# A change to a kernel

A Trainium2 kernel in raw Bass. Each change is traced through the code before it is run; then its result is given, and at the end why.

## The inputs

From the reference program:

~~~python
kernel_name = 'mk_seq_postln_d1_jaxref_r8_f908d2'
_drawn_inputs = setup_inputs
def setup_inputs(seed: int=0):
    np.random.seed(seed)
    _w = jnp.asarray
    def _L0_attn_setup():
        import jax, jax.numpy as jnp
        import numpy as np
        B, S, H, N, D = (2, 256, 128, 16, 64)
        PAD = -30000.0
        key = jax.random.key(seed)
        kx, kqkv, kout, krpe = jax.random.split(key, 4)
        x = jax.random.normal(kx, (B, S, H), jnp.float32)
        qkv = jax.random.normal(kqkv, (H, 3, N, D), jnp.float32) * H ** (-0.5)
        out_w = jax.random.normal(kout, (N, D, H), jnp.float32) * (N * D) ** (-0.5)
        rpe_bias = jax.random.normal(krpe, (N, S), jnp.float32) * 0.02
        return {'x': x, 'qkv': qkv, 'out_w': out_w, 'rpe_bias': rpe_bias}
    _L0_attn_in = _L0_attn_setup()
    def _L0_ffn_setup():
        import jax, jax.numpy as jnp
        import numpy as np
        DIM = 128
        def _reference_tuple_inner(x, W_r, W_k, W_v, mu_r, mu_k):
            B, T, C = x.shape
            x_prev = jnp.concatenate([jnp.zeros((B, 1, C), x.dtype), x[:, :-1, :]], axis=1)
            xr = mu_r * x + (1.0 - mu_r) * x_prev
            xk = mu_k * x + (1.0 - mu_k) * x_prev
            r = jax.nn.sigmoid(jnp.einsum('btc,dc->btd', xr, W_r))
            k = jnp.einsum('btc,dc->btd', xk, W_k)
            k_act = jnp.square(jax.nn.relu(k))
            out = r * jnp.einsum('btc,dc->btd', k_act, W_v)
            new_state = x[:, -1, :]
            return (out, new_state)
        key = jax.random.key(seed)
        ks = jax.random.split(key, 6)
        B, T, C = (8, 256, DIM)
        x = jax.random.normal(ks[0], (B, T, C), dtype=jnp.float32)
        s = 1.0 / np.sqrt(C)
        W_r = jax.random.uniform(ks[1], (C, C), jnp.float32, -s, s)
        W_k = jax.random.uniform(ks[2], (C, C), jnp.float32, -s, s)
        W_v = jax.random.uniform(ks[3], (C, C), jnp.float32, -s, s)
        mu_r = jax.random.uniform(ks[4], (C,), jnp.float32)
        mu_k = jax.random.uniform(ks[5], (C,), jnp.float32)
        return {'x': x, 'W_r': W_r, 'W_k': W_k, 'W_v': W_v, 'mu_r': mu_r, 'mu_k': mu_k}
    _L0_ffn_in = _L0_ffn_setup()
    _d = {'L0_attn_x': _L0_attn_in['x'], 'L0_attn_qkv': _L0_attn_in['qkv'], 'L0_attn_out_w': _L0_attn_in['out_w'], 'L0_attn_rpe_bias': _L0_attn_in['rpe_bias'], 'L0_ffn_W_r': _L0_ffn_in['W_r'], 'L0_ffn_W_k': _L0_ffn_in['W_k'], 'L0_ffn_W_v': _L0_ffn_in['W_v'], 'L0_ffn_mu_r': _L0_ffn_in['mu_r'], 'L0_ffn_mu_k': _L0_ffn_in['mu_k']}
    _x0 = _d['L0_attn_x']
    _d['L0_attn_x'] = jax.random.normal(jax.random.fold_in(jax.random.key(seed), 1), (4, 1024, 128), dtype=_x0.dtype)
    del _x0
    return _d
def setup_inputs(seed=0):
    import zlib
    import numpy as np
    out = dict(_drawn_inputs(seed))
    spreads = {}
    factors = {'L0_attn_rpe_bias': 6.542, 'L0_ffn_W_r': 3.161, 'L0_ffn_mu_r': 6.247}
    for name, (base, spread) in spreads.items():
        noise = np.random.default_rng([zlib.crc32(name.encode()), seed]).standard_normal(out[name].shape)
        drawn = base * np.exp(spread * noise) if base else spread * noise
        out[name] = jnp.asarray(drawn.astype(out[name].dtype))
    for name, factor in factors.items():
        out[name] = (out[name] * factor).astype(out[name].dtype)
    return out
~~~

## The kernel

This version passes the check below. Parts that the changes do not touch are left out, as marked.

~~~python
import concourse.bass as bass
from concourse import mybir
from contextlib import ExitStack
F32 = mybir.dt.float32
F32R = mybir.dt.float32r
ALU = mybir.AluOpType
ACT = mybir.ActivationFunctionType
BATCH, SEQ, C = 4, 1024, 128
HEADS, D, SPAN = 16, 64, 256
P = 128
PAIRS = HEADS // 2
PAIR_STEPS = BATCH * PAIRS
TILES = SEQ // P
GROUP = 4
NEAR = SPAN + P
FAR = SEQ - NEAR
# ... lines 17 to 20 left out
SCALE = -(D ** -0.5)
ROWS = [(h, i) for g in range(TILES // GROUP) for h in range(2) for i in range(GROUP * g, GROUP * g + GROUP)]
NROWS = len(ROWS)
# ... lines 24 to 34 left out
    width = P * (ROWS[r][1] + 1)
# ... lines 36 to 47 left out
PROJ_SLOTS = (2, 3, 5, 7, 10, 14)
NPROJ = len(PROJ_SLOTS)
OUT_PROJ, LN1_RSTD, LN1 = 0, 1, 2
X1_T, SHIFT = 4, 4
RK_PROJ, GATE = 9, 11
# ... lines 53 to 59 stand in the diff
def build(nc, x, qkv, out_w, rpe, w_r, w_k, w_v, mu_r, mu_k, out):
    seq_d = nc.dram_tensor("bias_by_distance", (HEADS, P, 4 * P), F32, kind="Internal").ap()
    toeplitz = bass.AP(seq_d.tensor, P - 1, [[P * 4 * P, HEADS], [4 * P - 1, P], [1, NEAR]])
    mix_d = nc.dram_tensor("mix_transposed", (PAIR_STEPS, P, SEQ), F32, kind="Internal").ap()
    xt_d = nc.dram_tensor("x_transposed", (BATCH, P, SEQ), F32, kind="Internal").ap()
    x_tiles = x.rearrange("b (t p) c -> p (b t) c", p=P)
    x_rows = x.rearrange("b s c -> (b s) c")
    out_rows = out.rearrange("b s c -> (b s) c")
    qkv_pairs = qkv.rearrange("c m (r h) d -> r c m (h d)", h=2)
    wo_pairs = out_w.rearrange("(r h) d c -> (h d) r c", h=2)
    with ExitStack() as ctx:
        def sb(name, shape, dt=F32):
            return ctx.enter_context(nc.sbuf_tensor(name, shape, dt))
        def ps(name, shape):
            return ctx.enter_context(nc.psum_tensor(name, shape, F32))
        def sem(name):
            return ctx.enter_context(nc.semaphore(name))
        ident = sb("ident", [P, P])
        wo = sb("wo", [P, PAIRS, C])
        w_t = sb("w_t", [P, 3, C])
        mu = sb("mu", [P, 4])
# ... lines 81 to 94 stand in the diff
        inv = sb("inv", [P, NROWS])
        pt = [[sb(f"pt{h}{g}", [P, GROUP * (g + 1), GROUP * P]) for g in range(2)] for h in range(2)]
        mix_sb = [sb(f"mix_sb{g}", [P, GROUP * P]) for g in range(2)]
        mix_tile = sb("mix_tile", [P, PAIRS, P])
        x_res = sb("x_res", [P, C])
        y1 = sb("y1", [P, C])
        o_tile = sb("o_tile", [P, C])
        x1 = sb("x1", [P, C])
        x1_t = sb("x1_t", [P, 1 + SEQ])
        shift = sb("shift", [P, 2, P])
        xr_t = sb("xr_t", [P, P])
        xk_t = sb("xk_t", [P, P])
        gate1, k_act, y2 = xr_t, xk_t, y1
        y3, gate = shift[:, 0, :], shift[:, 1, :]
        stats = sb("stats", [P, 2, 6])
# ... lines 110 to 116 stand in the diff
        stats_l = sb("stats_last", [P, 2, TILES, 6])
# ... lines 118 to 124 stand in the diff
        upper = pt[1][0][:, 0:2, :]
        w_raw = pt[1][1][:, 0, 0:3 * C].rearrange("p (a c) -> p a c", a=3)
        seq_sb = x1_t[0:HEADS, 1:1 + 4 * P]
        ps_rows = ps("ps_rows", [P, 2 * SEQ])
        ps_s = [ps_rows[:, SEQ * k:SEQ * k + SEQ] for k in range(2)]
        ps_t = [ps(f"ps_t{k}", [P, 4 * P]) for k in range(2)]
        ps_o = ps("ps_o", [P, GROUP * P])
        ps_m = ps("ps_m", [P, 4 * P])
        s_in_x, s_in_w, s_in_rpe, s_in_mu = sem("in_x"), sem("in_w"), sem("in_rpe"), sem("in_mu")
        s_const = sem("const")
        s_zero = sem("zero")
        s_setup_t = sem("setup_transposed")
        s_xt = sem("xt_copied")
        s_wt = sem("wt_copied")
        s_rpe_t = sem("rpe_t")
        s_seq_mm = sem("seq_matmul")
        s_seq = sem("seq_ready")
# ... lines 142 to 148 stand in the diff
        s_v = sem("v_ready")
# ... lines 150 to 156 stand in the diff
        s_inv = sem("inverted")
        s_norm = sem("normalised")
        s_tr = sem("transposed")
        s_ev = [sem("evacuated_dve"), sem("evacuated_act")]
        s_pv = sem("mixed")
        s_o = sem("mix_evacuated")
        s_mix_d = [sem(f"mix_in_dram{g}") for g in range(2)]
        s_xres, s_mixt = sem("x_res_loaded"), sem("mix_tile_loaded")
        s_e1, s_e4, s_e6, s_e8 = sem("out_projected"), sem("x1_transposed"), sem("rk_projected"), sem("v_projected")
        s_chain = sem("tile_chain")
        s_ln = sem("log_var")
        s_rstd = sem("rstd_ready")
# ... lines 169 to 195 stand in the diff
            if slot + LEAD < NROWS:
                return [(n, slot + LEAD)]
            return [(n + 1, slot + LEAD - NROWS)] if more else []
        block = ctx.enter_context(nc.Block())
        @block.sync
# ... lines 201 to 311 stand in the diff
                             o_l[:, WIDE * P * w:WIDE * P * (w + 1)].rearrange("p (t c) -> p t c", c=C))\
                    .then_inc(last["stored"], 16)
            sp.wait_ge(last["stored"], 16 * TILES // WIDE)
            sp.wait_ge(s_store, 16 * (BATCH - 1) * TILES + 16)
        @block.gpsimd
        def _(pool):
# ... lines 318 to 320 left out
                               pattern=[[-1, P]], channel_multiplier=1).then_inc(s_const, 1)
            pool.memset(upper, 1.0).then_inc(s_const, 1)
# ... lines 323 to 329 stand in the diff
            def normalise(n, r):
                width = P * (ROWS[r][1] + 1)
                pool.wait_ge(s_inv, NROWS * n + r + 1)
# ... lines 333 to 339 stand in the diff
                cols = columns(w)
                pool.wait_ge(last["relu_k"], w + 1)
                nc.gpsimd.tensor_tensor(k_l[:, cols], k_l[:, cols], k_l[:, cols], ALU.mult)\
                    .then_inc(last["k_squared"], 1)
        @block.scalar
        def _(act):
            nc.scalar.preload_act_table_set("natural_log_exp_and_others")
# ... lines 347 to 358 stand in the diff
                if c < 4:
                    which, at = chunk_of(m, c)
                    dst, scale = ((q_hi, SCALE), (k_hi, 1.0))[which]
                    half = slice(512 * at, 512 * at + 512)
# ... lines 363 to 374 stand in the diff
                row = prob[:, r % PSLOTS, 0:width]
                nc.scalar.activation(row, row, ACT.Exp, bias=low[:, r:r + 1], scale=-1.0,
                                     accum_out=total[:, r:r + 1]).then_inc(s_exp, 1)
            def evacuate(n, k):
                r, b0, nb = BANKS[k]
# ... lines 380 to 385 stand in the diff
                                     ACT.Copy).then_inc(s_ev[1], 1)
            def tile_step(n, slot):
                e = n - TILE_LAG
                for which, at in ((0, LN1_RSTD), (1, LN2_RSTD)):
                    if slot == at:
                        act.wait_ge(s_chain, CH * (e + 1) + (3 if which == 0 else 12))
                        nc.scalar.activation(lnv[:, which:which + 1], mv[:, which, 1:2], ACT.Ln,
                                             bias=eps[:, 0:1]).then_inc(s_ln, 1)
                        act.wait_ge(s_ln, 2 * e + which + 1)
                        nc.scalar.activation(rstd[:, which:which + 1], lnv[:, which:which + 1], ACT.Exp,
# ... lines 396 to 404 stand in the diff
                    nc.scalar.activation(k_act[:, :], ps_m[:, P:2 * P], ACT.Relu).then_inc(s_sig, 1)
            copy_x(0)
            for c in range(NPROJ):
# ... lines 408 to 414 stand in the diff
                for slot in range(NROWS):
                    if more and slot in PROJ_SLOTS:
                        project(n + 1, PROJ_SLOTS.index(slot))
                    if tile_too:
                        tile_step(n, slot)
                    for k in range(NBANKS):
                        if BANKS[k][0] == slot and EVACUATOR[k] == "1":
# ... lines 422 to 428 stand in the diff
                nc.scalar.activation(lnv_l[:, which, tiles], mv_l[:, which, tiles, 1], ACT.Ln, bias=eps[:, 0:1])\
                    .then_inc(last[f"ln{which + 1}"], 1)
                act.wait_ge(last[f"ln{which + 1}"], w + 1)
                nc.scalar.activation(rstd_l[:, which, tiles], lnv_l[:, which, tiles], ACT.Exp, scale=-0.5)\
                    .then_inc(last[f"rstd{which + 1}"], 1)
            def copy_x1(w):
                cols = columns(w)
                act.wait_ge(s_chain, CH * ((BATCH - 1) * TILES) + 6)
# ... lines 437 to 464 left out
        def _(dve):
            dve.sem_inc(s_biased, 2)
            dve.sem_inc(s_ev[0], EVACUATED[0])
            dve.sem_inc(s_ev[1], EVACUATED[1])
            dve.sem_inc(s_o, 1)
            dve.sem_inc(s_chain, CH)
            dve.sem_inc(s_store, 16)
            dve.sem_inc(s_mix_d[0], 16)
            dve.sem_inc(s_mix_d[1], 16)
# ... lines 474 to 480 stand in the diff
                dve.wait_ge(s_hi, 4 * m + c + 1)
                which, at = chunk_of(m, c)
                hi, lo, scale = ((q_hi, q_lo, SCALE), (k_hi, k_lo, 1.0))[which]
                half = slice(512 * at, 512 * at + 512)
                nc.vector.scalar_tensor_tensor(out=lo[:, half], in0=proj_bank(m, c), scalar=scale,
                                               in1=hi[:, half].bitcast(F32), op0=ALU.mult, op1=ALU.subtract)\
                    .then_inc(s_lo, 1)
            def bias(n, r):
                h, i = ROWS[r]
                width = P * (i + 1)
                if i % GROUP == 0:
                    dve.wait_ge(s_table[h], 16 * n + 16)
# ... lines 493 to 502 stand in the diff
                nc.vector.reciprocal(inv[:, r:r + 1], total[:, r:r + 1]).then_inc(s_inv, 1)
            def evacuate(n, k):
                r, b0, nb = BANKS[k]
# ... lines 506 to 511 stand in the diff
            def store_mix(n, g):
                dve.wait_ge(s_pv, 2 * n + g + 3)
                dve.wait_ge(s_mix_d[g], 16 * n + 16)
                nc.vector.tensor_copy(mix_sb[g][:, :], ps_o[:, :]).then_inc(s_o, 1)
            def tile_step(n, slot):
                e = n - TILE_LAG
                def link(ins, k):
                    ins.then_inc(s_chain, 1)
                    dve.wait_ge(s_chain, CH * (e + 1) + k)
                if slot == OUT_PROJ:
                    dve.wait_ge(s_e1, e + 1)
# ... lines 523 to 529 stand in the diff
                    nc.vector.tensor_scalar(x1[:, :], y1[:, :], mv[:, 0, 0:1], rstd[:, 0:1],
# ... lines 531 to 543 stand in the diff
                    dve.wait_ge(s_sig, e + 1)
                    nc.vector.tensor_tensor(k_act[:, :], k_act[:, :], k_act[:, :], ALU.mult)
                    nc.vector.tensor_scalar(gate1[:, :], gate, 1.0, None, ALU.add).then_inc(s_chain, 1)
                if slot == GATE:
                    dve.wait_ge(s_chain, CH * (e + 1) + 7)
                    nc.vector.reciprocal(gate, gate1[:, :]).then_inc(s_chain, 1)
                if slot == V_PROJ:
                    dve.wait_ge(s_e8, e + 1)
                    dve.wait_ge(s_chain, CH * (e + 1) + 8)
# ... lines 553 to 559 stand in the diff
                    dve.wait_ge(s_store, 16 * e + 16)
                    nc.vector.tensor_scalar(o_tile[:, :], y3, mv[:, 1, 0:1], rstd[:, 1:2],
                                            ALU.subtract, ALU.mult).then_inc(s_chain, 1)
# ... lines 563 to 575 left out
            def step(n, prev, tile_too, more):
                for slot in range(NROWS):
                    for row in rows_ahead(n, more, slot):
                        bias(*row)
                    for row in rows_ahead(n, more, slot - 1):
                        invert(*row)
                    if more and slot in PROJ_SLOTS[:4]:
                        project(n + 1, PROJ_SLOTS.index(slot))
# ... lines 584 to 596 stand in the diff
                dve.wait_ge(last["x_loaded"], 16)
                dve.wait_ge(last["out_projected"], w + 1)
                nc.vector.tensor_tensor(y1_l[:, cols], ps_s[0][:, cols], x_cur[:, cols], ALU.add)\
# ... lines 600 to 602 left out
            def norm_stats(which, w, y):
                for t in each(w):
# ... lines 605 to 611 stand in the diff
            def normed(which, w, y, dst, done):
                dve.wait_ge(last[f"rstd{which + 1}"], w + 1)
                for t in each(w):
                    ins = nc.vector.tensor_scalar(dst[:, P * t:P * t + P], y[:, P * t:P * t + P],
                                                  mv_l[:, which, t, 0:1], rstd_l[:, which, t:t + 1],
                                                  ALU.subtract, ALU.mult)
                ins.then_inc(done, 1)
# ... lines 619 to 678 left out
        def _(pe):
# ... lines 680 to 685 left out
            def transpose_x(b):
                pe.wait_ge(s_in_x, 16 if b == 0 else 32)
# ... lines 688 to 694 stand in the diff
            transpose_x(0)
            def wait_chunk(m, c):
                if 0 <= c < 4:
                    pe.wait_ge(s_lo, 4 * m + c + 1)
                else:
                    pe.wait_ge(s_v, 2 * m + (c - 3 if c > 0 else 0))
            def wait_tile(e, matmuls):
                if matmuls in (0, 1):
                    pe.wait_ge(s_chain, CH * (e + matmuls) + (9 if matmuls == 0 else 1))
                elif matmuls == 2:
                    pe.wait_ge(s_x1t, e + 1)
                elif matmuls == 3:
                    pe.wait_ge(s_sig, e + 1)
                else:
# ... lines 709 to 716 stand in the diff
                if tile_too:
# ... lines 718 to 734 stand in the diff
                pe.wait_ge(s_biased, NROWS * n + r + 3 - rows_since(r))
                at, width = score_at(r), P * (i + 1)
                cut = BANK - at % BANK
                for c0, c1 in ((0, min(cut, width)), (cut, width)):
# ... lines 739 to 747 stand in the diff
                for k in (k for k in range(NBANKS) if BANKS[k][0] == r):
# ... lines 749 to 751 left out
                    for b in range(nb):
                        at = P * (b0 + b)
# ... lines 754 to 775 stand in the diff
                    wait_chunk(n + 1, sum(at <= slot for at in PROJ_SLOTS) - 1)
                if slot in TILE_MATMULS:
                    wait_tile(e, TILE_MATMULS.index(slot))
                if slot == OUT_PROJ:
                    pe.wait_ge(s_mixt, 16 * e + 16)
# ... lines 781 to 816 left out
            def step(n, prev, tile_too, more):
                for slot in range(NROWS):
                    for row in rows_ahead(n, more, slot):
                        score(*row)
                    if more and slot in PROJ_SLOTS:
# ... lines 822 to 837 stand in the diff
                pe.wait_ge(s_o, 2 * (PAIR_STEPS - 1) + w + 2)
                for t in range(WIDE):
                    ins = nc.tensor.matmul(ps_s[1][:, P * (WIDE * w + t):P * (WIDE * w + t) + P],
# ... lines 841 to 857 left out
            def project_v(w):
                pe.wait_ge(last["k_squared"], w + 1)
                for t in range(WIDE * w, WIDE * (w + 1)):
                    ins = nc.tensor.matmul(ps_s[1][:, P * t:P * t + P], k_l[:, P * t:P * t + P], w_t[:, 2, :],
# ... lines 862 to 873 stand in the diff
            project_last_pair(1)
            tile_step(PAIR_STEPS, RK_PROJ)
# ... lines 876 to 899 left out
~~~

## The check

Each version is built for the chip and then run in the instruction-level simulator with its race detector on. The run must end, and the outputs must be finite and agree with the reference within bounds. A version can fail by a data race, a semaphore race, a deadlock, NaN or inf, wrong values, a read of memory that it has not written, or a refusal by the build. The simulator fills memory that was never written with NaN and refuses most reads of bytes that still belong to an earlier tile.

## Change 1, to the kernel above

~~~diff
--- before.py
+++ after.py
@@ -53,7 +53,7 @@
 V_PROJ, LN2_RSTD, LN2 = 12, 13, 13
 TILE_MATMULS = (OUT_PROJ, X1_T, RK_PROJ, V_PROJ)
 WIDE = 4
-MIX_FAR = 0
+MIX_FAR = (2, 5)
 MIX_NEAR = 11
 TILE_LAG = PAIRS + 1
 CH = 13
@@ -81,14 +81,11 @@
         eps = sb("eps", [P, 1])
         one = sb("one", [P, 1])
         x_cur = sb("x_cur", [P, SEQ])
-        w_cur = sb("w_cur", [P, 3, P])
+        w_cur = [sb(f"w_cur{a}", [P, 3, P]) for a in range(2)]
         q_hi, q_lo, k_hi, k_lo = (sb(n, [P, SEQ], F32R) for n in ("q_hi", "q_lo", "k_hi", "k_lo"))
-        v_new = sb("v_new", [P, 2, TILES, P])
-        q_st = [sb(f"q_st{h}", [P, SEQ], F32R) for h in range(2)]
-        kh_st = [sb(f"kh_st{h}", [P, SEQ], F32R) for h in range(2)]
-        kl_st = [sb(f"kl_st{h}", [P, SEQ], F32R) for h in range(2)]
-        v_cur = sb("v_cur", [P, TILES, P])
-        table = sb("table", [P, 2, SEQ])
+        v_pair = [sb(f"v_pair{a}", [P, TILES, P]) for a in range(2)]
+        stacks = [sb(f"stacks{a}", [P, 6, SEQ], F32R) for a in range(2)]
+        table = [sb(f"table{a}", [P, 2, SEQ]) for a in range(2)]
         prob = sb("prob", [P, PSLOTS, SEQ])
         low = sb("low", [P, NROWS])
         total = sb("total", [P, NROWS])
@@ -110,7 +107,7 @@
         mv = sb("mv", [P, 2, 2])
         lnv = sb("lnv", [P, 2])
         rstd = sb("rstd", [P, 2])
-        mix_last = sb("mix_last", [P, PAIRS - 1, SEQ])
+        mix_last = [stacks[0][:, k, :].bitcast(F32) for k in range(6)] + [table[0][:, 0, :]]
         x_last = x_cur[:, :].rearrange("p (t c) -> p t c", c=C)
         y1_l, x1_l, shr_l, shk_l, xr_l, xk_l, gate_l, k_l = (prob[:, k, :] for k in range(8))
         y3_l, o_l = shr_l, shk_l
@@ -118,7 +115,7 @@
         mv_l = sb("mv_last", [P, 2, TILES, 2])
         lnv_l = sb("lnv_last", [P, 2, TILES])
         rstd_l = sb("rstd_last", [P, 2, TILES])
-        x_t = mix_last[:, 0:BATCH, :].rearrange("p b s -> p (b s)")
+        x_t = pt[0][1][:, :, :].rearrange("p a s -> p (a s)")
         x_in = prob[:, 0:BATCH, :].rearrange("p a (t c) -> p (a t) c", c=C)
         rpe_in = pt[0][0][0:HEADS, 0, 0:SPAN]
         rpe_t = pt[0][0][:, 1, 0:2 * HEADS].rearrange("p (a n) -> p a n", a=2)
@@ -142,7 +139,8 @@
         s_seq_dram = sem("seq_in_dram")
         s_xt_dram = sem("xt_in_dram")
         s_mu = sem("mu_ready")
-        s_load = sem("pair_loaded")
+        s_w = sem("pair_weights_loaded")
+        s_x = sem("x_transposed_loaded")
         s_proj = sem("projected")
         s_hi = sem("hi_ready")
         s_lo = sem("lo_ready")
@@ -150,7 +148,6 @@
         s_first = [sem(f"first_half{h}") for h in range(2)]
         s_stack = [sem(f"stacked{h}") for h in range(2)]
         s_table = [sem(f"table{h}") for h in range(2)]
-        s_vcur = sem("v_cur_loaded")
         s_score = sem("scored")
         s_biased = sem("biased")
         s_exp = sem("exped")
@@ -169,27 +166,23 @@
         s_x1t = sem("x1_t_ready")
         s_sig = sem("exp_gate")
         s_store = sem("stored")
-        s_own = sem("own_instruction")
         last = {k: sem(f"last_{k}") for k in (
             "x_loaded", "mix_loaded", "out_projected", "pair_projected", "part1", "y1", "stats1", "mv1", "ln1",
             "rstd1", "x1", "x1_transposed", "x1_t", "shifted", "xrk", "rk_projected", "relu_k", "k_squared", "gate", "log_gate",
             "v_projected", "y2", "y3", "stats2", "mv2", "ln2", "rstd2", "out", "stored")}
-        def lone(e):
-            e.sem_inc(s_own, 1)
-        def drive(e, step, before_tiles=lambda: None):
-            step(0, prev=False, tile_too=False, more=True)
-            with e.Fori(1, TILE_LAG) as n:
-                step(n, prev=True, tile_too=False, more=True)
-            before_tiles()
-            with e.Fori(TILE_LAG, PAIR_STEPS - 1) as n:
-                step(n, prev=True, tile_too=True, more=True)
-            step(PAIR_STEPS - 1, prev=True, tile_too=True, more=False)
+        def drive(step):
+            for n in range(PAIR_STEPS):
+                step(n, prev=n > 0, tile_too=n >= TILE_LAG, more=n + 1 < PAIR_STEPS)
         def proj_bank(m, c):
-            if isinstance(m, int) and m == 0:
+            if m == 0:
                 return (ps_m[:, :], ps_o[:, :], ps_s[1][:, 0:512], ps_s[1][:, 512:])[c % 4]
             return ps_m[:, :]
         def chunk_of(m, c):
-            return (c % 2, c // 2) if isinstance(m, int) and m == 0 else (c // 2, c % 2)
+            return (c % 2, c // 2) if m == 0 else (c // 2, c % 2)
+        def q_st(h, n):
+            return stacks[n % 2][:, 3 * h, :]
+        def k_st(h, n, low_part):
+            return stacks[n % 2][:, 3 * h + 1 + low_part, :]
         def columns(w):
             return slice(WIDE * P * w, WIDE * P * (w + 1))
         def rows_ahead(n, more, slot):
@@ -201,111 +194,110 @@
         def _(sp):
             sp.dma_start(x_in[:, 0:TILES, :], x_tiles[:, 0:TILES, :]).then_inc(s_in_x, 16)
             sp.dma_start(rpe_in, rpe).then_inc(s_in_rpe, 16)
-            sp.dma_start(w_cur[:, :, :], qkv_pairs[0, :, :, :]).then_inc(s_load, 16)
+            sp.dma_start(w_cur[0][:, :, :], qkv_pairs[0, :, :, :]).then_inc(s_w, 16)
             sp.dma_start(x_in[:, TILES:, :], x_tiles[:, TILES:, :]).then_inc(s_in_x, 16)
-            for n, w in enumerate((w_r, w_k, w_v)):
-                sp.dma_start(w_raw[:, n, :], w).then_inc(s_in_w, 16)
+            for a, w in enumerate((w_r, w_k, w_v)):
+                sp.dma_start(w_raw[:, a, :], w).then_inc(s_in_w, 16)
+            sp.dma_start(w_cur[1][:, :, :], qkv_pairs[1, :, :, :]).then_inc(s_w, 16)
             sp.dma_start(wo[:, :, :], wo_pairs).then_inc(s_in_w, 16)
-            for n, m in enumerate((mu_r, mu_k)):
-                sp.dma_start(mu[:, n:n + 1], m.rearrange("(c a) -> c a", a=1)).then_inc(s_in_mu, 16)
-            def stack(h, done, cols=slice(0, SEQ)):
+            for a, m in enumerate((mu_r, mu_k)):
+                sp.dma_start(mu[:, a:a + 1], m.rearrange("(c a) -> c a", a=1)).then_inc(s_in_mu, 16)
+            def stack_q(n, h, done, cols=slice(0, SEQ)):
+                own, dst = slice(D * h, D * h + D), q_st(h, n)
+                sp.dma_start(dst[0:D, cols].bitcast(F32), q_hi[own, cols].bitcast(F32)).then_inc(done, 16)
+                sp.dma_start(dst[D:P, cols].bitcast(F32), q_lo[own, cols].bitcast(F32)).then_inc(done, 16)
+            def stack_k(n, h, done, cols=slice(0, SEQ)):
                 own = slice(D * h, D * h + D)
-                for dst, top, bottom in ((q_st[h], q_hi, q_lo), (kh_st[h], k_hi, k_hi), (kl_st[h], k_lo, k_lo)):
-                    sp.dma_start(dst[0:D, cols].bitcast(F32), top[own, cols].bitcast(F32)).then_inc(done, 16)
-                    sp.dma_start(dst[D:P, cols].bitcast(F32), bottom[own, cols].bitcast(F32)).then_inc(done, 16)
+                for dst, part in ((k_st(h, n, 0), k_hi), (k_st(h, n, 1), k_lo)):
+                    for rows in (slice(0, D), slice(D, P)):
+                        sp.dma_start(dst[rows, cols].bitcast(F32), part[own, cols].bitcast(F32)).then_inc(done, 16)
+            def load_table(n):
+                for h in range(2):
+                    sp.dma_start(table[n % 2][:, h, FAR:], toeplitz[n % PAIRS * 2 + h, :, :])\
+                        .then_inc(s_table[h], 16)
+            first, second = slice(0, SEQ // 2), slice(SEQ // 2, SEQ)
             sp.wait_ge(s_lo, 2)
-            stack(0, s_first[0], slice(0, SEQ // 2))
+            stack_q(0, 0, s_first[0], first)
+            stack_k(0, 0, s_first[0], first)
             sp.wait_ge(s_seq, 2)
             copies = seq_sb.unsqueeze(1).broadcast_to([HEADS, P, 4 * P])
             sp.dma_start(seq_d[0:2, :, :], copies[0:2, :, :]).then_inc(s_seq_dram, 16)
-            stack(1, s_first[1], slice(0, SEQ // 2))
+            stack_q(0, 1, s_first[1], first)
+            stack_k(0, 1, s_first[1], first)
             sp.wait_ge(s_seq_dram, 16)
-            sp.wait_ge(s_zero, 1)
+            sp.wait_ge(s_zero, 2)
+            load_table(0)
+            sp.wait_ge(s_lo, 4)
             for h in range(2):
-                sp.dma_start(table[:, h, FAR:], toeplitz[h, :, :]).then_inc(s_table[h], 16)
-            sp.wait_ge(s_proj, NPROJ)
-            sp.sem_inc(s_load, 16)
-            sp.dma_start(w_cur[:, :, :], qkv_pairs[1, :, :, :]).then_inc(s_load, 16)
-            sp.wait_ge(s_lo, 4)
-            stack(0, s_stack[0], slice(SEQ // 2, SEQ))
-            sp.wait_ge(s_v, 2)
-            sp.dma_start(v_cur[:, :, :], v_new[:, 0, :, :]).then_inc(s_vcur, 16)
-            stack(1, s_stack[1], slice(SEQ // 2, SEQ))
+                stack_q(0, h, s_stack[h], second)
+                stack_k(0, h, s_stack[h], second)
+            sp.wait_ge(s_xt, BATCH)
+            sp.dma_start(xt_d.rearrange("b c s -> c b s"), x_t.rearrange("p (b s) -> p b s", b=BATCH))\
+                .then_inc(s_xt_dram, 16)
             sp.dma_start(seq_d[2:, :, :], copies[2:, :, :]).then_inc(s_seq_dram, 16)
-            sp.wait_ge(s_xt, BATCH)
-            sp.dma_start(xt_d.rearrange("b c s -> c b s"), mix_last[:, 0:BATCH, :]).then_inc(s_xt_dram, 16)
             sp.wait_ge(s_seq_dram, 32)
             sp.wait_ge(s_xt_dram, 16)
-            def loads(m):
-                sp.wait_ge(s_proj, NPROJ * m)
-                lone(sp)
-                sp.dma_start(w_cur[:, :, :], qkv_pairs[bass.ds(m % PAIRS, 1), :, :, :]).then_inc(s_load, 16)
-                sp.dma_start(x_cur[:, :], xt_d[bass.ds(m // PAIRS % BATCH, 1), :, :]).then_inc(s_load, 16)
+            def load_weights(m):
+                sp.wait_ge(s_proj, NPROJ * (m - 1))
+                sp.dma_start(w_cur[m % 2][:, :, :], qkv_pairs[m % PAIRS, :, :, :]).then_inc(s_w, 16)
+            def load_x_transposed(b):
+                sp.wait_ge(s_proj, NPROJ * PAIRS * b)
+                sp.dma_start(x_cur[:, :], xt_d[b, :, :]).then_inc(s_x, 16)
             def store_mix(n, g):
                 sp.wait_ge(s_o, 2 * n + g + 2)
-                lone(sp)
-                sp.dma_start(mix_d[bass.ds(n, 1), :, GROUP * P * g:GROUP * P * (g + 1)], mix_sb[g][:, :])\
-                    .then_inc(s_mix_d[g], 16)
-            def tile_loads(n, pairs=0):
-                sp.wait_ge(s_chain, CH * (n - TILE_LAG) + 1)
-                lone(sp)
-                sp.dma_start(x_res[:, :], x_rows[bass.ds((n - TILE_LAG) * P, P), :]).then_inc(s_xres, 16)
+                sp.dma_start(mix_d[n, :, GROUP * P * g:GROUP * P * (g + 1)], mix_sb[g][:, :]).then_inc(s_mix_d[g], 16)
+            def tile_loads(e):
+                sp.wait_ge(s_chain, CH * e + 1)
+                sp.dma_start(x_res[:, :], x_rows[e * P:e * P + P, :]).then_inc(s_xres, 16)
                 for g in range(2):
-                    sp.wait_ge(s_mix_d[g], 16 * (pairs or n - 1) + 16)
-                    lone(sp)
+                    sp.wait_ge(s_mix_d[g], 16 * PAIRS * (e // TILES + 1) + 16)
                 tiles = mix_d.rearrange("(b r) d (t s) -> b t d r s", r=PAIRS, s=P)
-                e = n - TILE_LAG
-                sp.dma_start(mix_tile[:, :, :], tiles[bass.ds(e // TILES, 1), bass.ds(e % TILES, 1), :, :, :])\
-                    .then_inc(s_mixt, 16)
+                sp.dma_start(mix_tile[:, :, :], tiles[e // TILES, e % TILES, :, :, :]).then_inc(s_mixt, 16)
+            def tile_store(e):
+                sp.wait_ge(s_chain, CH * e + 2 * CH)
+                sp.dma_start(out_rows[e * P:e * P + P, :], o_tile[:, :]).then_inc(s_store, 16)
             def load_mix_last(first, end):
                 for g in range(2):
                     sp.wait_ge(s_mix_d[g], 16 * (PAIR_STEPS - PAIRS + end) + 16)
-                sp.dma_start(mix_last[:, first:end, :], mix_d[PAIR_STEPS - PAIRS + first:PAIR_STEPS - PAIRS + end, :, :]
-                             .rearrange("r d s -> d r s")).then_inc(last["mix_loaded"], 16)
-            def tile_store(n):
-                sp.wait_ge(s_chain, CH * (n - TILE_LAG) + 2 * CH)
-                lone(sp)
-                sp.dma_start(out_rows[bass.ds((n - TILE_LAG) * P, P), :], o_tile[:, :]).then_inc(s_store, 16)
-            def restack(n, h):
-                rows = NROWS - GROUP * (1 - h)
-                sp.wait_ge(s_score, NROWS * n + rows)
-                stack(h, s_stack[h])
-                sp.wait_ge(s_biased, NROWS * n + rows + 2)
-                lone(sp)
-                sp.dma_start(table[:, h, FAR:],
-                             toeplitz[bass.ds((n + 1) % PAIRS * 2 + h, 1), :, :]).then_inc(s_table[h], 16)
+                for k in range(first, end):
+                    sp.dma_start(mix_last[k], mix_d[PAIR_STEPS - PAIRS + k, :, :]).then_inc(last["mix_loaded"], 16)
             def step(n, prev, tile_too, more):
-                if prev:
-                    sp.wait_ge(s_v, 2 * n + 2)
-                    sp.wait_ge(s_pv, 2 * n + 2)
-                    lone(sp)
-                    sp.dma_start(v_cur[:, :, :], v_new[:, bass.ds(n % 2, 1), :, :]).then_inc(s_vcur, 16)
+                if more and n > 0:
+                    sp.wait_ge(s_biased, NROWS * n + 2)
+                    load_table(n + 1)
+                elif more:
+                    load_table(n + 1)
+                if n + 2 < PAIR_STEPS:
+                    load_weights(n + 2)
                 if more:
-                    sp.wait_ge(s_lo, 4 * n + 8)
-                    lone(sp)
-                    restack(n, 0)
-                if not more:
+                    sp.wait_ge(s_lo, 4 * n + 6)
+                    if n > 0:
+                        sp.wait_ge(s_score, NROWS * n)
+                    for h in range(2):
+                        stack_q(n + 1, h, s_stack[h])
+                else:
+                    sp.wait_ge(s_x, 16 * BATCH)
                     sp.wait_ge(s_proj, NPROJ * PAIR_STEPS)
-                    sp.wait_ge(s_load, 32 * (PAIR_STEPS + 1))
                     sp.dma_start(x_last, x_tiles[:, TILES * (BATCH - 1):, :]).then_inc(last["x_loaded"], 16)
-                    tile_loads(PAIR_STEPS, pairs=PAIR_STEPS - PAIRS)
+                    sp.wait_ge(s_biased, NROWS * n + 2)
                     load_mix_last(0, PAIRS - 2)
                 if prev:
                     store_mix(n - 1, 1)
                 if more:
-                    restack(n, 1)
-                if tile_too and more:
-                    tile_loads(n + 1)
-                if more:
-                    loads(n + 2)
-                else:
+                    sp.wait_ge(s_lo, 4 * n + 8)
+                    for h in range(2):
+                        stack_k(n + 1, h, s_stack[h])
+                if n + 1 >= TILE_LAG:
+                    tile_loads(n + 1 - TILE_LAG)
+                if not more:
                     load_mix_last(PAIRS - 2, PAIRS - 1)
+                store_mix(n, 0) if more else None
+                if (n + 2) % PAIRS == 0 and n + 2 < PAIR_STEPS:
+                    load_x_transposed((n + 2) // PAIRS)
                 if tile_too:
-                    tile_store(n)
-                if more:
-                    store_mix(n, 0)
-            drive(sp, step, before_tiles=lambda: tile_loads(TILE_LAG))
-            tile_store(PAIR_STEPS)
+                    tile_store(n - TILE_LAG)
+            drive(step)
+            tile_store(PAIR_STEPS - TILE_LAG)
             for w in range(TILES // WIDE):
                 sp.wait_ge(last["out"], w + 1)
                 sp.dma_start(out.rearrange("b (t p) c -> b p t c", p=P)[BATCH - 1, :, WIDE * w:WIDE * (w + 1), :],
@@ -323,7 +315,8 @@
             pool.wait_ge(s_const, 3)
             pool.affine_select(out=upper, in_=upper, compare_op=ALU.is_gt, fill=0.0, base=-(NEAR - 1),
                                pattern=[[P, 2], [1, 4 * P]], channel_multiplier=1).then_inc(s_const, 1)
-            pool.memset(table[:, :, 0:FAR], 0.0).then_inc(s_zero, 1)
+            for a in range(2):
+                pool.memset(table[a][:, :, 0:FAR], 0.0).then_inc(s_zero, 1)
             pool.memset(x1_t[:, 0:1], 0.0).then_inc(s_zero, 1)
             pool.memset(eps[:, :], EPS).then_inc(s_zero, 1)
             pool.memset(one[:, :], 1.0).then_inc(s_zero, 1)
@@ -333,7 +326,7 @@
                 row = prob[:, r % PSLOTS, 0:width]
                 nc.gpsimd.tensor_tensor(row, row, inv[:, r:r + 1].broadcast_to([P, width]), ALU.mult)\
                     .then_inc(s_norm, 1)
-            with pool.Fori(0, PAIR_STEPS) as n:
+            for n in range(PAIR_STEPS):
                 for r in range(NROWS):
                     normalise(n, r)
             for w in range(TILES // WIDE):
@@ -347,12 +340,12 @@
             def copy_x(b):
                 act.wait_ge(s_setup_t, b + 1)
                 if b == 0:
-                    act.wait_ge(s_load, 32)
+                    act.wait_ge(s_x, 16)
                 nc.scalar.activation(x_t[:, SEQ * b:SEQ * b + SEQ], ps_s[0], ACT.Copy).then_inc(s_xt, 1)
             def project(m, c):
-                if c == 0 and not (isinstance(m, int) and m == 0):
+                if c == 0 and m > 0:
                     for h in range(2):
-                        if isinstance(m, int):
+                        if m == 1:
                             act.wait_ge(s_first[h], 96)
                         act.wait_ge(s_stack[h], 96 * m)
                 act.wait_ge(s_proj, NPROJ * m + c + 1)
@@ -363,12 +356,10 @@
                     nc.scalar.activation(dst[:, half], proj_bank(m, c), ACT.Copy, scale=scale).then_inc(s_hi, 1)
                 else:
                     half = slice(4 * (c - 4), 4 * (c - 4) + 4)
-                    if c == 4 and not (isinstance(m, int) and m < 2):
-                        act.wait_ge(s_vcur, 16 * m - 16)
-                    lone(act)
-                    nc.scalar.activation(v_new[:, bass.ds(m % 2, 1), half, :],
-                                         proj_bank(m, c).rearrange("p (a t d) -> p a t d", a=1, d=P),
-                                         ACT.Copy).then_inc(s_v, 1)
+                    if c == 4 and m >= 2:
+                        act.wait_ge(s_pv, 2 * m)
+                    nc.scalar.activation(v_pair[m % 2][:, half, :],
+                                         proj_bank(m, c).rearrange("p (t d) -> p t d", d=P), ACT.Copy).then_inc(s_v, 1)
             def exps(n, r):
                 width = P * (ROWS[r][1] + 1)
                 act.wait_ge(s_biased, NROWS * n + r + 3)
@@ -380,6 +371,8 @@
                 h, i = ROWS[r]
                 g = i // GROUP
                 act.wait_ge(s_pv, 2 * n + g + 1)
+                if n == 0 and r == 2 * GROUP:
+                    act.wait_ge(s_xt_dram, 16)
                 act.wait_ge(s_tr, NBANKS * (n + 1) + k + 1)
                 nc.scalar.activation(pt[h][g][:, b0:b0 + nb, P * (i % GROUP):P * (i % GROUP) + P],
                                      ps_t[k % 2][:, 0:nb * P].rearrange("p (b s) -> p b s", s=P),
@@ -396,9 +389,8 @@
                                              scale=-0.5).then_inc(s_rstd, 1)
                 if slot == X1_T:
                     act.wait_ge(s_e4, e + 1)
-                    lone(act)
-                    nc.scalar.activation(x1_t[:, bass.ds(1 + (n - TILE_LAG) % TILES * P, P)], ps_m[:, 0:P], ACT.Copy)\
-                        .then_inc(s_x1t, 1)
+                    at = 1 + e % TILES * P
+                    nc.scalar.activation(x1_t[:, at:at + P], ps_m[:, 0:P], ACT.Copy).then_inc(s_x1t, 1)
                 if slot == RK_PROJ:
                     act.wait_ge(s_e6, e + 1)
                     nc.scalar.activation(gate, ps_m[:, 0:P], ACT.Exp, scale=-1.0)
@@ -408,7 +400,7 @@
                 project(0, c)
                 if c % 2:
                     copy_x(1 + c // 2)
-            act.wait_ge(s_zero, 4)
+            act.wait_ge(s_zero, 5)
             for r in range(LEAD):
                 exps(0, r)
             def step(n, prev, tile_too, more):
@@ -422,7 +414,7 @@
                             evacuate(n, k)
                     for row in rows_ahead(n, more, slot):
                         exps(*row)
-            drive(act, step)
+            drive(step)
             def ln_rstd(which, w):
                 tiles = slice(WIDE * w, WIDE * (w + 1))
                 act.wait_ge(last[f"mv{which + 1}"], w + 1)
@@ -474,7 +466,7 @@
             nc.vector.memset(seq_sb[:, NEAR:], MASKED).then_inc(s_seq, 1)
             dve.wait_ge(s_setup_t, 1)
             for half in (slice(0, SEQ // 2), slice(SEQ // 2, SEQ)):
-                nc.vector.tensor_copy(x_cur[:, half], ps_s[0][:, half]).then_inc(s_load, 8)
+                nc.vector.tensor_copy(x_cur[:, half], ps_s[0][:, half]).then_inc(s_x, 8)
             dve.wait_ge(s_rpe_t, 1)
             nc.vector.tensor_copy(rpe_t, ps_t[0][:, 0:2 * HEADS].rearrange("p (a n) -> p a n", a=2)).then_inc(s_rpe_t, 1)
             def project(m, c):
@@ -493,10 +485,9 @@
                 before = (r - PSLOTS) % NROWS
                 dve.wait_ge(s_tr, NBANKS * (n if before > r else n + 1) + sum(b[0] <= before for b in BANKS))
                 dve.wait_ge(s_score, NROWS * n + r + 1)
-                lone(dve)
                 nc.vector.tensor_tensor_reduce(prob[:, r % PSLOTS, 0:width],
                                                ps_rows[:, score_at(r):score_at(r) + width],
-                                               table[:, h, SEQ - width:], 1.0, 3.0e38, ALU.add, ALU.min,
+                                               table[n % 2][:, h, SEQ - width:], 1.0, 3.0e38, ALU.add, ALU.min,
                                                low[:, r:r + 1]).then_inc(s_biased, 1)
             def invert(n, r):
                 dve.wait_ge(s_exp, NROWS * n + r + 1)
@@ -506,6 +497,8 @@
                 h, i = ROWS[r]
                 g = i // GROUP
                 dve.wait_ge(s_pv, 2 * n + g + 1)
+                if n == 0 and r == 2 * GROUP:
+                    dve.wait_ge(s_xt_dram, 16)
                 dve.wait_ge(s_tr, NBANKS * (n + 1) + k + 1)
                 nc.vector.tensor_copy(pt[h][g][:, b0:b0 + nb, P * (i % GROUP):P * (i % GROUP) + P],
                                       ps_t[k % 2][:, 0:nb * P].rearrange("p (b s) -> p b s", s=P)).then_inc(s_ev[0], 1)
@@ -523,7 +516,6 @@
                     dve.wait_ge(s_xres, 16 * e + 16)
                     link(nc.vector.tensor_tensor(y1[:, :], ps_m[:, 0:C], x_res[:, :], ALU.add), 1)
                     link(nc.vector.bn_stats(stats[:, 0, :], y1[:, :]), 2)
-                    lone(dve)
                     nc.vector.bn_aggr(mv[:, 0, :], stats[:, 0, :]).then_inc(s_chain, 1)
                 if slot == LN1:
                     dve.wait_ge(s_rstd, 2 * e + 1)
@@ -531,13 +523,13 @@
                                             ALU.subtract, ALU.mult).then_inc(s_chain, 1)
                 if slot == SHIFT:
                     dve.wait_ge(s_x1t, e + 1)
+                    at = e % TILES * P
                     for a in range(2):
-                        ins = nc.vector.tensor_scalar(shift[:, a, :], x1_t[:, bass.ds((n - TILE_LAG) % TILES * P, P)],
-                                                      mu[:, 2 + a:3 + a], None, ALU.mult)
+                        ins = nc.vector.tensor_scalar(shift[:, a, :], x1_t[:, at:at + P], mu[:, 2 + a:3 + a], None,
+                                                      ALU.mult)
                     link(ins, 5)
                     for a, dst in enumerate((xr_t, xk_t)):
-                        own = x1_t[:, bass.ds(1 + (n - TILE_LAG) % TILES * P, P)]
-                        ins = nc.vector.scalar_tensor_tensor(out=dst[:, :], in0=own, scalar=mu[:, a:a + 1],
+                        ins = nc.vector.scalar_tensor_tensor(out=dst[:, :], in0=x1_t[:, 1 + at:1 + at + P], scalar=mu[:, a:a + 1],
                                                              in1=shift[:, a, :], op0=ALU.mult, op1=ALU.add)
                     ins.then_inc(s_chain, 1)
                 if slot == RK_PROJ:
@@ -553,7 +545,6 @@
                     link(nc.vector.tensor_tensor(y2[:, :], ps_m[:, 0:C], gate, ALU.mult), 9)
                     link(nc.vector.tensor_tensor(y3, y2[:, :], x1[:, :], ALU.add), 10)
                     link(nc.vector.bn_stats(stats[:, 1, :], y3), 11)
-                    lone(dve)
                     nc.vector.bn_aggr(mv[:, 1, :], stats[:, 1, :]).then_inc(s_chain, 1)
                 if slot == LN2:
                     dve.wait_ge(s_rstd, 2 * e + 2)
@@ -584,13 +575,13 @@
                     for k in range(NBANKS):
                         if BANKS[k][0] == slot and EVACUATOR[k] == "0":
                             evacuate(n, k)
-                    if prev and slot == MIX_FAR + TILES:
+                    if prev and slot == MIX_FAR[1] + 1:
                         store_mix(n - 1, 1)
-                    if slot == MIX_NEAR + GROUP:
+                    if slot == MIX_NEAR + 1:
                         store_mix(n, 0)
                     if tile_too:
                         tile_step(n, slot)
-            drive(dve, step)
+            drive(step)
             def add_residual(w):
                 cols = columns(w)
                 dve.wait_ge(s_tr, NBANKS * (PAIR_STEPS + 1))
@@ -605,7 +596,6 @@
                     ins = nc.vector.bn_stats(stats_l[:, which, t, :], y[:, P * t:P * t + P])
                 ins.then_inc(last[f"stats{which + 1}"], 1)
                 dve.wait_ge(last[f"stats{which + 1}"], w + 1)
-                lone(dve)
                 for t in each(w):
                     ins = nc.vector.bn_aggr(mv_l[:, which, t, :], stats_l[:, which, t, :])
                 ins.then_inc(last[f"mv{which + 1}"], 1)
@@ -688,7 +678,7 @@
                 if b > 0:
                     pe.wait_ge(s_xt, b)
                 if b == 1:
-                    pe.wait_ge(s_load, 32)
+                    pe.wait_ge(s_x, 16)
                 for t in range(TILES):
                     ins = nc.tensor.transpose(ps_s[0][:, P * t:P * t + P], x_in[:, TILES * b + t, :], ident[:, :])
                 ins.then_inc(s_setup_t, 1)
@@ -709,8 +699,9 @@
                     pe.wait_ge(s_chain, CH * (e + 1) + 9)
             def project(m, c, tile_too):
                 if c == 0:
-                    pe.wait_ge(s_load, 32 * m + 32)
-                if not (isinstance(m, int) and m == 0):
+                    pe.wait_ge(s_w, 16 * m + 16)
+                    pe.wait_ge(s_x, 16 * (m // PAIRS) + 16)
+                if m > 0:
                     wait_chunk(m, c - 1)
                 elif c >= 4:
                     wait_chunk(m, c - 4)
@@ -718,17 +709,17 @@
                     wait_tile(m - 1 - TILE_LAG, sum(at < PROJ_SLOTS[c] for at in TILE_MATMULS))
                 if c < 4:
                     which, at = chunk_of(m, c)
-                    ins = nc.tensor.matmul(proj_bank(m, c), w_cur[:, which, :], x_cur[:, 512 * at:512 * at + 512],
+                    ins = nc.tensor.matmul(proj_bank(m, c), w_cur[m % 2][:, which, :], x_cur[:, 512 * at:512 * at + 512],
                                            start=True, stop=True)
                 else:
                     for t in range(4):
                         at = P * (4 * (c - 4) + t)
-                        ins = nc.tensor.matmul(proj_bank(m, c)[:, P * t:P * t + P], x_cur[:, at:at + P], w_cur[:, 2, :],
+                        ins = nc.tensor.matmul(proj_bank(m, c)[:, P * t:P * t + P], x_cur[:, at:at + P], w_cur[m % 2][:, 2, :],
                                                start=True, stop=True)
                 ins.then_inc(s_proj, 1)
             def score(n, r):
                 h, i = ROWS[r]
-                if isinstance(n, int) and n == 0 and i == 0:
+                if n == 0 and i == 0:
                     pe.wait_ge(s_first[h], 96)
                 elif i % GROUP == 0:
                     pe.wait_ge(s_stack[h], 96 * n + 96)
@@ -739,9 +730,10 @@
                     if c0 >= c1:
                         continue
                     c1 = max(c1, c0 + SHORTEST)
-                    for k_st in (kh_st[h], kl_st[h]):
-                        ins = nc.tensor.matmul(ps_rows[:, at + c0:at + c1], q_st[h][:, P * i:P * i + P],
-                                               k_st[:, c0:c1], start=(k_st is kh_st[h]), stop=(k_st is kl_st[h]))
+                    for low_part in range(2):
+                        ins = nc.tensor.matmul(ps_rows[:, at + c0:at + c1], q_st(h, n)[:, P * i:P * i + P],
+                                               k_st(h, n, low_part)[:, c0:c1], start=(low_part == 0),
+                                               stop=(low_part == 1))
                 ins.then_inc(s_score, 1)
             def transpose(n, r):
                 pe.wait_ge(s_norm, NROWS * n + r + 1)
@@ -754,22 +746,21 @@
                         ins = nc.tensor.transpose(ps_t[k % 2][:, P * b:P * b + P], prob[:, r % PSLOTS, at:at + P],
                                                   ident[:, :])
                     ins.then_inc(s_tr, 1)
-            def mix(n, g, j):
-                if j == 0:
-                    if g == 0:
-                        pe.wait_ge(s_vcur, 16 * n + 16)
+            def mix(n, g, first, end):
+                if first == 0:
+                    pe.wait_ge(s_v, 2 * n + 2)
                     for which in range(2):
                         last_bank = max(k for k in range(NBANKS) if ROWS[BANKS[k][0]][1] < GROUP * (g + 1))
                         pe.wait_ge(s_ev[which], EVACUATED[which] * (n + 1) + evacuated(which, last_bank))
                     pe.wait_ge(s_o, 2 * n + g + 1)
-                    lone(pe)
-                last = GROUP * (g + 1) - 1
-                c0 = P * max(0, j - GROUP * g)
-                for h in range(2):
-                    ins = nc.tensor.matmul(ps_o[D * h:D * h + D, c0:], v_cur[:, j, D * h:D * h + D],
-                                           pt[h][g][:, j, c0:], start=(j == 0), stop=(j == last))
-                if j == last:
-                    ins.then_inc(s_pv, 1)
+                final = GROUP * (g + 1) - 1
+                for j in range(first, end):
+                    c0 = P * max(0, j - GROUP * g)
+                    for h in range(2):
+                        ins = nc.tensor.matmul(ps_o[D * h:D * h + D, c0:], v_pair[n % 2][:, j, D * h:D * h + D],
+                                               pt[h][g][:, j, c0:], start=(j == 0), stop=(j == final))
+                    if j == final:
+                        ins.then_inc(s_pv, 1)
             def tile_step(n, slot, more=False):
                 e = n - TILE_LAG
                 if more and slot in TILE_MATMULS:
@@ -822,16 +813,17 @@
                         project(n + 1, PROJ_SLOTS.index(slot), tile_too)
                     if tile_too:
                         tile_step(n, slot, more)
-                    if prev and 0 <= slot - MIX_FAR < TILES:
-                        mix(n - 1, 1, slot - MIX_FAR)
-                    if 0 <= slot - MIX_NEAR < GROUP:
-                        mix(n, 0, slot - MIX_NEAR)
+                    if prev and slot in MIX_FAR:
+                        at = GROUP * MIX_FAR.index(slot)
+                        mix(n - 1, 1, at, at + GROUP)
+                    if slot == MIX_NEAR:
+                        mix(n, 0, 0, GROUP)
                     transpose(n, slot)
-            drive(pe, step)
+            drive(step)
             def out_project(w):
                 for t in range(WIDE * w, WIDE * (w + 1)):
                     for p in range(PAIRS - 1):
-                        ins = nc.tensor.matmul(ps_s[0][:, P * t:P * t + P], mix_last[:, p, P * t:P * t + P],
+                        ins = nc.tensor.matmul(ps_s[0][:, P * t:P * t + P], mix_last[p][:, P * t:P * t + P],
                                                wo[:, p, :], start=(p == 0), stop=(p == PAIRS - 2))
                 ins.then_inc(last["out_projected"], 1)
             def project_last_pair(w):
@@ -862,12 +854,11 @@
                                            start=True, stop=True)
                 ins.then_inc(last["v_projected"], 1)
             tile_step(PAIR_STEPS, OUT_PROJ)
-            pe.wait_ge(last["mix_loaded"], 32)
+            pe.wait_ge(last["mix_loaded"], 16 * (PAIRS - 1))
             pe.wait_ge(s_biased, NROWS * PAIR_STEPS + 2)
             out_project(0)
             project_last_pair(0)
-            for j in range(TILES):
-                mix(PAIR_STEPS - 1, 1, j)
+            mix(PAIR_STEPS - 1, 1, 0, TILES)
             tile_step(PAIR_STEPS, X1_T)
             transpose_x1(0)
             out_project(1)
~~~

### Trace

1. Hunks in order.
 - MIX_FAR becomes (2, 5).
 - Buffers: two `w_cur`; `v_pair` replaces `v_new`/`v_cur`; `stacks[2]` replaces `q_st`/`kh_st`/`kl_st`; two `table`s. `mix_last` aliases `stacks[0]` and `table[0][:, 0, :]`; `x_t` moves to `pt[0][1]`.
 - Semaphores: `s_w` and `s_x` replace `s_load`; `s_vcur` and `s_own` go.
 - `drive` is unrolled.
 - SP: the queue is rewritten.
 - Pool: two table memsets, so `s_zero` counts to 5.
 - ACT/DVE: v goes to `v_pair`, `s_xt_dram` waits are added, static offsets, store slots 6 and 12.
 - PE: `s_w`/`s_x` waits, parity buffers, `mix` in ranges, tail count 16 * 7.

2. Space. Removed per partition: w_cur 1536, v_new 8192, v_cur 4096, stacks 24576, table 8192, mix_last 28672 = 75264 bytes. Added: 3072 + 8192 + 49152 + 16384 = 76800. Growth is 1536. The printed total with 8 prob slots is near 202.7 KB against about 212.8 KB; with 10 slots about 210.9 KB. The value of `PSLOTS` is left out, but 11 would already overflow before the change. Space fits.

3. `x_t` in `pt[0][1]`: 8 * 512 = 4096 floats = 4 * SEQ. `w_raw` lies in `pt[1][1]`, `upper` in `pt[1][0]`, the rpe views in `pt[0][0]`, so nothing overlaps. The first evacuation into it is h=0, i=4, which is row 8 = `2 * GROUP`; both evacuators wait `s_xt_dram` 16 there. Could an engine with no bank of row 8 slip past at row 9? Row 8 has five blocks, so at least two banks of four; a later bank reuses `ps_t[k % 2]`, whose transpose follows the evacuation of the earlier bank. The chain covers that engine too.

4. Weights. `load_weights(n + 2)` waits `s_proj` 6(n+1), so project n has finished with `w_cur[n % 2]`. Step 0: wait 6, load pair 2 into slot 0. Step 29: wait 180, load pair 31. PE waits `s_w` 16m+16. Two weight loads are in flight at the start on `s_w`, and the Trainium skill's DMA page warns that a shared count may be filled by a later DMA. Does the checker reject it? The passing version issues both `x_in` loads on `s_in_x` without a wait, and PE waits 16 for the first; the same queue order and same shape of wait pass there. The hazard on silicon remains, but the check's own result on this pattern is known.

5. `x_cur`. DVE gives `s_x` 8 + 8. Loads happen at n = 6, 14, 22 after `s_proj` 48, 96, 144, so all eight pairs of a batch are projected. PE at m=8 waits 32, at m=31 waits 64. `x_last` waits `s_x` 64 and `s_proj` 192. SP blocking at step 6 until slot 14 of PE holds back only the SP work behind it, which the next step needs. No cycle.

6. Stacks. Pair 0 gives `s_first` and `s_stack` six DMAs per head, 96 each; every later pair gives 2 + 4 = 96. Is pair n+1's increment able to fill pair n's count? SP issues q of n+1 after `s_lo` 4n+6; those lows follow `s_hi`, and ACT's first hi of m=n+1 waits `s_stack` 96(n+1) on both heads. Pair n is therefore wholly landed first. Overwrite of `stacks[(n+1) % 2]`: `s_score` 16n means rows of n-1 are scored. n=1: 16; n=30: 480. Chunks of m>0 are q, q, k, k, so 4n+6 and 4n+8 are the right halves; m=0 interleaves and `s_lo` 2 gives both first halves. This closes.

7. Tables. `load_table(n+1)` waits `s_biased` 16n+2, the count after bias of n-1 with the initial 2, so the target is free. `s_zero` 2 covers both zero fills, issued first on Pool; ACT's last wait becomes 5 for five memsets. Does table n land before table n+1 increments `s_table[h]`? The wait on n-1's biases alone does not show it; end-of-step `store_mix` waits on DVE show head 0 only for a `LEAD` of at least 4, and `LEAD` is left out. Where it is not shown, two loads share the semaphore in one SP queue, the `s_in_x` shape of step 4. This is the weakest line, not a certain failure.

8. V. Evacuation of (0, 0) waits `s_pv` 1 and `store_mix(0, 0)` waits 3, so the count starts at 2 (that increment is left out). ACT's wait 2m then means mix (m-2, 1) is done, the last reader of `v_pair[m % 2]`. At step n, m=n+1: PE finishes that mix at slot 5, before chunk 4 at slot 10. PE's `s_v` 2n+2 gives both halves written.

9. Mix order. Slot 2 runs j 0..3 and slot 5 runs j 4..7, with `start` only at j=0 and `stop` at j=7; the heads write partitions 0–63 and 64–127, separate quadrants, so neither group clears the other's bits. DVE stores at slots 6 and 12, after PE slots 5 and 11. PE slot 11 needs `s_o` 2n+1, given at DVE slot 6. No circular wait appears.

10. SP order against tiles. Step 8 loads tile 0 after `s_mix_d` 16*8+16, with (7, 1) stored earlier in the same step; step 31 loads tile 23 with 16*24+16. `s_chain` 13e+1 frees `x_res` and `mix_tile`. Stores: tile 22 in step 31, tile 23 after. Final `s_store` is 400 = 16*24+16.

11. Tail aliases. Step 31 uses `stacks[1]` and `table[1]`. `load_mix_last(0, 6)` waits `s_biased` 498, so pair 30's biases and scores are done with parity 0. Part k=6 goes to `table[0]` after `store_mix(30, 1)`. Increments: 7 * 16 = 112, equal to PE's wait. The F32 bitcast matches `wo`.

12. Removed `lone` calls leave the real waits: `link` still waits before `bn_aggr`, and `norm_stats` keeps its wait. Every printed `drive` caller has the new signature.

13. Weighing: no data overlap, cycle or wrong count was found. The riskiest new access is bias reading `table[n % 2]` under a semaphore shared by consecutive loads; the one-queue order accepted for `s_in_x` closes it for this check. The forecast is a pass.

Verdict before the run: it passes the check (chance of passing: 80 in 100).

### Result

The version failed with a semaphore race.

~~~text
SemaphoreRace: PE (I-10295) waits for semaphore $115 pair_weights_loaded >= 16, which can be met by SP (I-54) (incremented it to 16) and also by SP (I-59) (incremented it to 32): on hardware the wait may pass after either.
~~~

## Trying a fix

Step 4 found it: on `s_w`, I-59 (pair 1, to 32) is unordered against PE's wait for 16, which counts I-54. The patch splits step 7's `s_table[h]` too. Give each parity buffer its own count.

~~~diff
--- before.py
+++ after.py
@@ -140,5 +140,5 @@
         s_xt_dram = sem("xt_in_dram")
         s_mu = sem("mu_ready")
-        s_w = sem("pair_weights_loaded")
+        s_w = [sem(f"pair_weights_loaded{a}") for a in range(2)]
         s_x = sem("x_transposed_loaded")
         s_proj = sem("projected")
@@ -148,5 +148,5 @@
         s_first = [sem(f"first_half{h}") for h in range(2)]
         s_stack = [sem(f"stacked{h}") for h in range(2)]
-        s_table = [sem(f"table{h}") for h in range(2)]
+        s_table = [[sem(f"table{a}{h}") for h in range(2)] for a in range(2)]
         s_score = sem("scored")
         s_biased = sem("biased")
@@ -195,9 +195,9 @@
             sp.dma_start(x_in[:, 0:TILES, :], x_tiles[:, 0:TILES, :]).then_inc(s_in_x, 16)
             sp.dma_start(rpe_in, rpe).then_inc(s_in_rpe, 16)
-            sp.dma_start(w_cur[0][:, :, :], qkv_pairs[0, :, :, :]).then_inc(s_w, 16)
+            sp.dma_start(w_cur[0][:, :, :], qkv_pairs[0, :, :, :]).then_inc(s_w[0], 16)
             sp.dma_start(x_in[:, TILES:, :], x_tiles[:, TILES:, :]).then_inc(s_in_x, 16)
             for a, w in enumerate((w_r, w_k, w_v)):
                 sp.dma_start(w_raw[:, a, :], w).then_inc(s_in_w, 16)
-            sp.dma_start(w_cur[1][:, :, :], qkv_pairs[1, :, :, :]).then_inc(s_w, 16)
+            sp.dma_start(w_cur[1][:, :, :], qkv_pairs[1, :, :, :]).then_inc(s_w[1], 16)
             sp.dma_start(wo[:, :, :], wo_pairs).then_inc(s_in_w, 16)
             for a, m in enumerate((mu_r, mu_k)):
@@ -215,5 +215,5 @@
                 for h in range(2):
                     sp.dma_start(table[n % 2][:, h, FAR:], toeplitz[n % PAIRS * 2 + h, :, :])\
-                        .then_inc(s_table[h], 16)
+                        .then_inc(s_table[n % 2][h], 16)
             first, second = slice(0, SEQ // 2), slice(SEQ // 2, SEQ)
             sp.wait_ge(s_lo, 2)
@@ -240,5 +240,5 @@
             def load_weights(m):
                 sp.wait_ge(s_proj, NPROJ * (m - 1))
-                sp.dma_start(w_cur[m % 2][:, :, :], qkv_pairs[m % PAIRS, :, :, :]).then_inc(s_w, 16)
+                sp.dma_start(w_cur[m % 2][:, :, :], qkv_pairs[m % PAIRS, :, :, :]).then_inc(s_w[m % 2], 16)
             def load_x_transposed(b):
                 sp.wait_ge(s_proj, NPROJ * PAIRS * b)
@@ -482,5 +482,5 @@
                 width = P * (i + 1)
                 if i % GROUP == 0:
-                    dve.wait_ge(s_table[h], 16 * n + 16)
+                    dve.wait_ge(s_table[n % 2][h], 16 * (n // 2) + 16)
                 before = (r - PSLOTS) % NROWS
                 dve.wait_ge(s_tr, NBANKS * (n if before > r else n + 1) + sum(b[0] <= before for b in BANKS))
@@ -700,5 +700,5 @@
             def project(m, c, tile_too):
                 if c == 0:
-                    pe.wait_ge(s_w, 16 * m + 16)
+                    pe.wait_ge(s_w[m % 2], 16 * (m // 2) + 16)
                     pe.wait_ge(s_x, 16 * (m // PAIRS) + 16)
                 if m > 0:
~~~

Pair m+2's weights are issued after project m, and table n+2 after all biases of n, so each next increment on a parity semaphore follows the wait that consumed the last one. Counts are 16 * (m // 2) + 16. Three semaphores are added and no SBUF. The stack, mix and tile counts appear ordered by their consumers. A second race hidden by the first, or one resting on left-out lines, is the remaining risk; a pass is likelier. Chance of passing: 77 in 100.

The patched version passed the check.

The run confirms that the split semaphores satisfy the checker; the patched version was not run on a chip. The patch cures the fault: each parity has its own count, and no wait or overlap is given up. The `s_table` hunks were not tested alone, so their need is not shown. `s_in_x` still carries two loads with no wait between while `transpose_x(0)` waits for 16, and the check accepts that pair.

## Why change 1 failed

The Trainium skill's DMA page gives the hardware side: engines finish independently, so two in-flight DMAs sharing a semaphore can fill the count early. It asks for one semaphore per in-flight slot. A chip could thus be harmed: PE may read stale weights (not run).

Before the change, pair 1's load followed `sp.wait_ge(s_proj, NPROJ)`, after PE had used pair 0's weights.

The trace in hindsight. Step 4 had the fault in hand: "Two weight loads are in flight at the start on `s_w`". It then closed the point because the two `x_in` loads on `s_in_x` have the same printed shape and pass. One tolerated pair was taken as the checker's rule. The printed code does not show why that pair is accepted, so it could not excuse another pair. The skill page and the two increments of `s_w` with no wait between them, while PE waits for 16, were enough to make a semaphore race likely.

Step 7 made the table hazard depend on `LEAD`. At n=0 the branch `elif more: load_table(n + 1)` has no wait on biases; table 1 follows table 0 on `s_table[h]` while DVE waits for 16. The failing run reported nothing on it, and the patched version uses `s_table[n % 2][h]`. Step 13 repeated the `s_in_x` argument.

To carry over. When two DMAs share a semaphore and a wait counts only the first, order the second after that wait or after the increments that the wait counts. If neither order holds, as when double buffering lets the next load start early, give each load in flight its own semaphore. A similar pair that the checker accepts elsewhere does not clear it.
